# Folding the identity term of the second graph layer into a prepared weight matrix, with a reordering of logits and diffusion work in step 1

A Trainium2 kernel in raw Bass, reviewed for correctness before it was run.

## The reference

~~~python
import numpy as np
import jax
import jax.numpy as jnp
def _softmax(x, axis=-1):
    return jax.nn.softmax(x, axis=axis)
def _gelu(x):
    return jax.nn.gelu(x, approximate=True)
def _silu(x):
    return jax.nn.silu(x)
def _sigmoid(x):
    return jax.nn.sigmoid(x)
def _layernorm(x, axis=-1, eps=1e-05):
    m = jnp.mean(x, axis=axis, keepdims=True)
    v = jnp.var(x, axis=axis, keepdims=True)
    return (x - m) / jnp.sqrt(v + eps)
def _scatter_add(tgt, idx, src, axis=0):
    return tgt.at[idx].add(src)
def _segment_sum(src, seg, n):
    return jax.ops.segment_sum(src, seg, n)
kernel_name = 'mk_adj_preln_d2_adj_r2_98922b'
def setup_inputs(seed: int=0):
    np.random.seed(seed)
    _w = jnp.asarray
    def _rec_inputs():
        import jax
        import jax.numpy as jnp
        _gk = jax.random.key(seed)
        x = 0.5 + 0.2887 * jax.random.normal(jax.random.fold_in(_gk, 1), (2048, 512), jnp.float32)
        _a = jax.random.bernoulli(jax.random.fold_in(_gk, 2), 0.00390625, (2048, 2048))
        _a = jnp.logical_or(_a, jnp.eye(2048, dtype=bool))
        _af = _a.astype(jnp.float32)
        _af = _af * jax.random.uniform(jax.random.fold_in(_gk, 3), (2048, 2048), jnp.float32, 0.05, 1)
        adj = _af
        return (x, adj)
    x, adj = _rec_inputs()
    def _L0_gnn_setup():
        import jax, jax.numpy as jnp
        import numpy as np
        NBITS = 4
        N_NODES = 4096
        IN_F = 512
        OUT_F = 512
        def _act_quant(x, alpha, b):
            n = float(2 ** b - 1)
            xd = x / alpha
            xc = jnp.minimum(xd, 1.0)
            xq = jnp.round(xc * n) / n
            return xq * alpha
        def _weight_quant(w, alpha, b):
            n = float(2 ** b - 1)
            wd = w / alpha
            wc = jnp.clip(wd, -1.0, 1.0)
            wq = jnp.round(jnp.abs(wc) * n) / n * jnp.sign(wc)
            return wq * alpha
        key = jax.random.key(seed)
        k1, k2, k3 = jax.random.split(key, 3)
        stdv = 1.0 / np.sqrt(OUT_F)
        inp = {'input': jax.random.uniform(k1, (N_NODES, IN_F), dtype=jnp.float32), 'adj': jax.random.uniform(k2, (N_NODES, N_NODES), dtype=jnp.float32), 'adj_scaling_factor': jnp.float32(2.0), 'weight': jax.random.uniform(k3, (IN_F, OUT_F), minval=-stdv, maxval=stdv, dtype=jnp.float32), 'wgt_alpha': jnp.float32(3.0), 'act_alpha': jnp.float32(1.0), 'act_alpha2': jnp.float32(1.0)}
        return inp
    _L0_gnn_all = _L0_gnn_setup()
    _L0_gnn_in = {k: v for k, v in _L0_gnn_all.items() if k in ('adj_scaling_factor', 'weight', 'wgt_alpha', 'act_alpha', 'act_alpha2')}
    del _L0_gnn_all
    def _L1_gnn_setup():
        import jax, jax.numpy as jnp
        import numpy as np
        D_IN, D_ATTN, STEPS = (512, 64, 2)
        P_TOP, TAU, LN_EPS = (0.9, 1.0, 1e-05)
        N = 2048
        def _xavier(key, shape):
            fan_in, fan_out = (shape[0], shape[1])
            lim = jnp.sqrt(6.0 / (fan_in + fan_out))
            return jax.random.uniform(key, shape, jnp.float32, -lim, lim)
        def _adj_from_feats(Xa, W1, W2, W3):
            Q = Xa @ W1
            K = Xa @ W3
            logits = Q @ W2 @ K.T / TAU
            n = logits.shape[1]
            order = jnp.argsort(-logits, axis=1)
            vals = jnp.take_along_axis(logits, order, axis=1)
            probs = jax.nn.softmax(vals, axis=1)
            csum = jnp.cumsum(probs, axis=1)
            k_i = jnp.sum(csum < P_TOP, axis=1) + 1
            keep = jnp.arange(n)[None, :] < k_i[:, None]
            masked_sorted = jnp.where(keep, vals, -jnp.inf)
            rows = jnp.arange(n)[:, None]
            masked = jnp.full_like(logits, -jnp.inf).at[rows, order].set(masked_sorted)
            return jax.nn.softmax(masked, axis=1)
        key = jax.random.key(seed)
        ks = jax.random.split(key, 12)
        X = jax.random.normal(ks[0], (N, D_IN), jnp.float32)
        S = jax.random.uniform(ks[1], (N, N), jnp.float32)
        W1 = _xavier(ks[2], (D_IN, D_ATTN))
        W3 = _xavier(ks[3], (D_IN, D_ATTN))
        W2 = _xavier(ks[4], (D_ATTN, D_ATTN))
        U1_0 = _xavier(ks[5], (D_IN, D_IN))
        U1_1 = _xavier(ks[6], (D_IN, D_IN))
        U2_0 = _xavier(ks[7], (D_IN, D_IN))
        U2_1 = _xavier(ks[8], (D_IN, D_IN))
        gamma = jnp.ones((D_IN,), jnp.float32)
        beta = jnp.zeros((D_IN,), jnp.float32)
        return {'X': X, 'S': S, 'W1': W1, 'W2': W2, 'W3': W3, 'U1_0': U1_0, 'U1_1': U1_1, 'U2_0': U2_0, 'U2_1': U2_1, 'gamma': gamma, 'beta': beta}
    _L1_gnn_all = _L1_gnn_setup()
    _L1_gnn_in = {k: v for k, v in _L1_gnn_all.items() if k in ('W1', 'W2', 'W3', 'U1_0', 'U1_1', 'U2_0', 'U2_1', 'gamma', 'beta')}
    del _L1_gnn_all
    return {'x': x, 'adj': adj, 'L0_gnn_adj_scaling_factor': _L0_gnn_in['adj_scaling_factor'], 'L0_gnn_weight': _L0_gnn_in['weight'], 'L0_gnn_wgt_alpha': _L0_gnn_in['wgt_alpha'], 'L0_gnn_act_alpha': _L0_gnn_in['act_alpha'], 'L0_gnn_act_alpha2': _L0_gnn_in['act_alpha2'], 'L1_gnn_W1': _L1_gnn_in['W1'], 'L1_gnn_W2': _L1_gnn_in['W2'], 'L1_gnn_W3': _L1_gnn_in['W3'], 'L1_gnn_U1_0': _L1_gnn_in['U1_0'], 'L1_gnn_U1_1': _L1_gnn_in['U1_1'], 'L1_gnn_U2_0': _L1_gnn_in['U2_0'], 'L1_gnn_U2_1': _L1_gnn_in['U2_1'], 'L1_gnn_gamma': _L1_gnn_in['gamma'], 'L1_gnn_beta': _L1_gnn_in['beta']}
def reference(x, adj, L0_gnn_adj_scaling_factor, L0_gnn_weight, L0_gnn_wgt_alpha, L0_gnn_act_alpha, L0_gnn_act_alpha2, L1_gnn_W1, L1_gnn_W2, L1_gnn_W3, L1_gnn_U1_0, L1_gnn_U1_1, L1_gnn_U2_0, L1_gnn_U2_1, L1_gnn_gamma, L1_gnn_beta):
    import jax
    import jax.numpy as jnp
    def _L0_gnn_ref(input, adj, adj_scaling_factor, weight, wgt_alpha, act_alpha, act_alpha2):
        import jax, jax.numpy as jnp
        import numpy as np
        NBITS = 4
        N_NODES = 4096
        IN_F = 512
        OUT_F = 512
        def _act_quant(x, alpha, b):
            n = float(2 ** b - 1)
            xd = x / alpha
            xc = jnp.minimum(xd, 1.0)
            xq = jnp.round(xc * n) / n
            return xq * alpha
        def _weight_quant(w, alpha, b):
            n = float(2 ** b - 1)
            wd = w / alpha
            wc = jnp.clip(wd, -1.0, 1.0)
            wq = jnp.round(jnp.abs(wc) * n) / n * jnp.sign(wc)
            return wq * alpha
        bit = NBITS
        wb = bit - 1
        mean = jax.lax.stop_gradient(jnp.mean(weight))
        std = jax.lax.stop_gradient(jnp.std(weight, ddof=1))
        w_norm = (weight - mean) / std
        weight_q = _weight_quant(w_norm, wgt_alpha, wb)
        x = _act_quant(input, act_alpha, bit)
        wgt_delta = wgt_alpha / (2 ** (bit - 1) - 1)
        act_delta = act_alpha / (2 ** bit - 1)
        support = jnp.matmul(x / act_delta, weight_q / wgt_delta)
        support = support * act_delta * wgt_delta
        support = jax.nn.relu(support)
        support_q = _act_quant(support, act_alpha2, bit)
        support_delta = act_alpha2 / (2 ** bit - 1)
        output = jnp.matmul(adj / adj_scaling_factor, support_q / support_delta)
        return output * adj_scaling_factor * support_delta
    def _L1_gnn_ref(X, S, W1, W2, W3, U1_0, U1_1, U2_0, U2_1, gamma, beta):
        import jax, jax.numpy as jnp
        import numpy as np
        D_IN, D_ATTN, STEPS = (512, 64, 2)
        P_TOP, TAU, LN_EPS = (0.9, 1.0, 1e-05)
        N = 2048
        def _xavier(key, shape):
            fan_in, fan_out = (shape[0], shape[1])
            lim = jnp.sqrt(6.0 / (fan_in + fan_out))
            return jax.random.uniform(key, shape, jnp.float32, -lim, lim)
        def _adj_from_feats(Xa, W1, W2, W3):
            Q = Xa @ W1
            K = Xa @ W3
            logits = Q @ W2 @ K.T / TAU
            n = logits.shape[1]
            order = jnp.argsort(-logits, axis=1)
            vals = jnp.take_along_axis(logits, order, axis=1)
            probs = jax.nn.softmax(vals, axis=1)
            csum = jnp.cumsum(probs, axis=1)
            k_i = jnp.sum(csum < P_TOP, axis=1) + 1
            keep = jnp.arange(n)[None, :] < k_i[:, None]
            masked_sorted = jnp.where(keep, vals, -jnp.inf)
            rows = jnp.arange(n)[:, None]
            masked = jnp.full_like(logits, -jnp.inf).at[rows, order].set(masked_sorted)
            return jax.nn.softmax(masked, axis=1)
        n = X.shape[0]
        S = S + jnp.eye(n, dtype=X.dtype)
        R = S / jnp.clip(S.sum(axis=1, keepdims=True), 1e-12)
        Z = jnp.zeros_like(X)
        Xf, Xa = (X, X)
        U1s, U2s = ((U1_0, U1_1), (U2_0, U2_1))
        for s in range(STEPS):
            A = _adj_from_feats(Xa, W1, W2, W3)
            Xf = R @ Xf
            Xa = A @ Xa
            Z = Z + (Xf @ U1s[s] + Xa @ U2s[s])
        Y = X + Z
        mu = Y.mean(axis=-1, keepdims=True)
        var = Y.var(axis=-1, keepdims=True)
        return (Y - mu) * jax.lax.rsqrt(var + LN_EPS) * gamma + beta
    h = jnp.maximum(_layernorm(x, axis=-1), 0.0)
    x = x + _L0_gnn_ref(h, adj, L0_gnn_adj_scaling_factor, L0_gnn_weight, L0_gnn_wgt_alpha, L0_gnn_act_alpha, L0_gnn_act_alpha2)
    h = jnp.maximum(_layernorm(x, axis=-1), 0.0)
    x = x + _L1_gnn_ref(h, adj, L1_gnn_W1, L1_gnn_W2, L1_gnn_W3, L1_gnn_U1_0, L1_gnn_U1_1, L1_gnn_U2_0, L1_gnn_U2_1, L1_gnn_gamma, L1_gnn_beta)
    return x
_drawn_inputs = setup_inputs
def setup_inputs(seed=0):
    import zlib
    import numpy as np
    out = dict(_drawn_inputs(seed))
    spreads = {'L1_gnn_gamma': (1.0, 0.2), 'L1_gnn_beta': (0.0, 0.274)}
    factors = {}
    for name, (base, spread) in spreads.items():
        noise = np.random.default_rng([zlib.crc32(name.encode()), seed]).standard_normal(out[name].shape)
        drawn = base * np.exp(spread * noise) if base else spread * noise
        out[name] = jnp.asarray(drawn.astype(out[name].dtype))
    for name, factor in factors.items():
        out[name] = (out[name] * factor).astype(out[name].dtype)
    return out
~~~

## The kernel before

This version passed the check below.

Parts that the change does not touch are left out, as marked.

~~~python
import numpy as np
import concourse.bass as bass
from concourse import mybir
from contextlib import ExitStack
F32, F16, I32 = mybir.dt.float32, mybir.dt.float16, mybir.dt.int32
ALU, ACT, AX = mybir.AluOpType, mybir.ActivationFunctionType, mybir.AxisListType
P = 128
N, D, DA = 2048, 512, 64
T = N // P
KC = D // P
G = 4
NG = T // G
CH = 512
NC = N // CH
ROUND = 12582912.0
EPS = 1e-5
SX, SW, SA, SV = 2.0 ** 10, 2.0 ** 8, 2.0 ** 10, 2.0 ** 8
SE = 2.0 ** 13
E_TOP = 1.001
TOP_P = 0.9
Z_P, PHI_P = (1.3, 1.2816), 0.1755
SEARCH = (4, 4)
E_LOW = 2.0 ** -15
BISECT = 42
NEVER = 0
LOG_N = 11
OVERSHOOT = (1.3, 1.2)
PER_E = 2.0 ** 23 / np.log(2.0)
UNIT = 127 * 2.0 ** 23
CAP, FLOOR = (2.0, 0.5), 15 * np.log(2.0)
SKEW = 0.0430 * 2.0 ** 23
NEAR = 0.75
TINY = 1e-30
ROOT = float(0x1FBD1DF5)
SLACK = 2.0 ** -21
BELOW = float(np.uint32(0xBFFFFFFF).view(np.float32))
ABOVE = float(np.uint32(0x3FFFFFFF).view(np.float32))
WIN = 8
(U, D_, HI, DHI, UP, DP, LO, DLO, DU, DD, WU, WD, R0, R1, S0, S1, B0, B1, F_, TGT, THR, MEAN, MSQ, VAR, SIG, LNU,
 A1, A2, BAD, DEN, FLIP, RS, SIDE, NEXT, SAFE) = range(35)
OPEN = 1
RUN = 4
R_FIRST = 9
R_LATE = 4
R_BEHIND = ((0, 1, 1, 1), (1, 3, 4, 3))
R_HI = 2 * T
R_ALL = R_HI + T
def first_use(s, g):
    return R_FIRST + sum(R_BEHIND[s][:g]) + g * G
def diffusion(s, g):
    first = R_FIRST + sum(R_BEHIND[s][:g]) + s * (T - R_LATE)
    return [divmod(first + j, T) for j in range(R_BEHIND[s][g])]
BANK_USES = [[("r", c + s * (T - R_LATE)) for c in range(R_FIRST)] for s in range(2)]
for _s in range(2):
# ... lines 55 to 58 left out
class Chain:
    def __init__(self, eng, sem, base=0):
        self.eng, self.sem, self.base, self.n = eng, sem, base, 0
    def __call__(self, ins, behind=0):
        self.n += 1
        ins.then_inc(self.sem, 1)
        self.eng.wait_ge(self.sem, self.base + self.n - behind)
    def free(self, ins):
        self.n += 1
        ins.then_inc(self.sem, 1)
def build(nc, x, adjT, scal, w, W1T, W2, W3, U10, U11, U20, U21, gamma, beta, out):
    ctx = ExitStack()
    with ctx:
        def sb(name, shape, dt):
            return ctx.enter_context(nc.sbuf_tensor(name, shape, dt))
        def bank(name):
            return ctx.enter_context(nc.psum_tensor(name, [P, CH], F32))
        def sem(name):
            return ctx.enter_context(nc.semaphore(name))
        def dram(name, shape, dt):
            return nc.dram_tensor(name, shape, dt, kind="Internal").ap()
# ... lines 80 to 86 left out
        XR = sb("XR", [P, T, 2, D], F16)
        VR = sb("VR", [P, T, 2, D], F16)
        x_all = XR[:, :, :, :].rearrange("p t h d -> p t (h d)").bitcast(F32)
        E = sb("E", [P, 2 * G, N], F32)
        Phh = sb("Phh", [P, N], F16)
# ... lines 92 to 94 left out
        AT, ET = turns[:, 0, :, :, :], turns[:, 1, :, :, :]
        WS = sb("WS", [P, N], F32)
        UW = sb("UW", [P, KC, 2, D], F16)
        UV = sb("UV", [P, KC, 2, D], F16)
        AH = sb("AH", [P, T, P], F16)
        WPK = sb("WPK", [P, KC, 2, P], F16)
        gb = sb("gb", [P, 2, D], F32)
        gam, bet = gb[:, 0, :], gb[:, 1, :]
        order = gb[:, :, :].rearrange("p a d -> p (a d)").bitcast(F16)
        XF = sb("XF", [P, D], F32)
        XHL = sb("XHL", [P, 2, D], F16)
        XT = sb("XT", [P, 2, KC, P], F16)
        PKf = sb("PKf", [P, P], F32)
        WF = sb("WF", [P, D], F32)
        UO = sb("UO", [P, D], F32)
        RT = sb("RT", [P, D], F32)
        VHL = sb("VHL", [P, 2, D], F16)
        AD = sb("AD", [P, D], F32)
        ident = sb("ident", [P, P], F16)
        ident32 = sb("ident32", [P, P], F32)
        minus = sb("minus", [P, P], F16)
        minus_e = sb("minus_e", [P, P], F16)
        diag = sb("diag", [P, 2, 2, P], F16)
        id_sw = sb("id_sw", [P, P], F16)
        sc = sb("sc", [P, 32], F32)
        mv = sb("mv", [P, T, 2], F32)
        st6 = sb("st6", [P, 4, 6], F32)
        rstd = sb("rstd", [P, T], F32)
        powc = sb("powc", [P, 2, T], F32)
        rinv = sb("rinv", [P, T], F32)
        rden = sb("rden", [P, 2 * G], F32)
        ls = sb("ls", [P, 2 * G, NC], F32)
        lq = sb("lq", [P, 2 * G, 2], F32)
        tot = sb("tot", [P, 2 * G], F32)
        nmx = sb("nmx", [P, 2 * G], F32)
        g4 = sb("g4", [P, 35, G], F32)
        gi2 = sb("gi2", [P, 4, G], I32)
        squares = sb("squares", [P, N // 2], mybir.dt.bfloat16)
        w8 = sb("w8", [P, G, WIN], F32)
        pre = sb("pre", [P, 3, G, 8 + 1 + WIN], F32)
        ge = sb("ge", [P, G, 1 + WIN], F32)
        h8 = sb("h8", [P, G, WIN], F32)
# ... lines 137 to 139 left out
        ZT = Khl[:, 0, 0:2 * D].bitcast(F32)
        FIN = [(G * b, G * b + G) for b in range(NG - 1)] + [(T - G, T - 1), (T - 1, T)]
# ... lines 142 to 144 left out
        sup = E[:, 0:2, :].rearrange("p a n -> p (a n)").bitcast(F16).rearrange("p (t d) -> p t d", t=T)
        U10p = E[:, 2, :].bitcast(F16).rearrange("p (k h d) -> p k h d", k=KC, h=2)
        U11p = E[:, 3, :].bitcast(F16).rearrange("p (k h d) -> p k h d", k=KC, h=2)
        raw = E[:, 4:6, :]
        misc = E[:, 6, :].rearrange("p (a d) -> p a d", a=4)
# ... lines 150 to 152 left out
        xq = [ET[:, h, :, :].rearrange("p t c -> p (t c)").rearrange("p (t d) -> p t d", t=G) for h in range(2)]
        wq = E[:, 7, 0:N // 2].bitcast(F16).rearrange("p (k d) -> p k d", k=KC)
        w1t = E[0:DA, 7, N // 2:N // 2 + D]
        w2s = E[0:DA, 7, N // 2 + D:N // 2 + D + DA]
        w3s = misc[:, 3, 0:KC * DA].rearrange("p (k d) -> p k d", k=KC)
        w_raw = ET[:, :, :, :].rearrange("p h t c -> p (h t c)").bitcast(F32).rearrange("p (k d) -> p k d", k=KC)
        u_raw = WS[:, :].rearrange("p (k d) -> p k d", k=KC)
        u_parts = (U10p, U11p, UW, UV)
        at_hi = (AT[:, 0, :, :], AH[:, :, :])
        LB = [bank("LB0"), bank("LB1")]
        TB = [bank("TB0"), bank("TB1")]
        AB, RB, XB, UB = bank("AB"), bank("RB"), bank("XB"), bank("UB")
        (s_const, s_ident, s_scal, s_win, s_uin, s_wsmall, s_gb, s_vmean, s_wstat, s_wvar, s_lnvar, s_quantw, s_wscale,
         s_uscaled, s_upart_h, s_upart_l, s_lnpow, s_xq, s_xqT, s_xqTc, s_mm1, s_mm1r, s_sup, s_w12, s_wpk) = [sem(n) for n in (
            "s_const", "s_ident", "s_scal", "s_win", "s_uin", "s_wsmall", "s_gb", "s_vmean", "s_wstat", "s_wvar", "s_lnvar",
            "s_quantw", "s_wscale", "s_uscaled", "s_upart_h", "s_upart_l", "s_lnpow", "s_xq", "s_xqT", "s_xqTc",
            "s_mm1", "s_mm1r", "s_sup", "s_w12", "s_wpk")]
        s_part = sem("s_part")
        s_lifted = sem("s_lifted")
        s_diag, s_diagout = sem("s_diag"), sem("s_diagout")
        s_order = sem("s_order")
        s_raw, s_ah, s_al, s_mm2, s_atout, s_x1, s_x1out, s_var, s_pow = [sem(n) for n in (
            "s_raw", "s_ah", "s_al", "s_mm2", "s_atout", "s_x1", "s_x1out", "s_var", "s_pow")]
        s_xf, s_xh, s_xl, s_xout, s_xT, s_xTh, s_xTs, s_xTc, s_u, s_ue, s_uout, s_v, s_ve, s_vh, s_vl, s_vout, \
            s_pk, s_pkc, s_pklo = [sem(n) for n in (
                "s_xf", "s_xh", "s_xl", "s_xout", "s_xT", "s_xTh", "s_xTs", "s_xTc", "s_u", "s_ue", "s_uout",
                "s_v", "s_ve", "s_vh", "s_vl", "s_vout", "s_pk", "s_pkc", "s_pklo")]
        s_lf, s_lc, s_sq, s_max, s_exp, s_any, s_kept, s_rden = [
            sem(n) for n in ("s_lf", "s_lc", "s_sq", "s_max", "s_exp", "s_any", "s_kept", "s_rden")]
        s_tf, s_eh, s_ts, s_et, s_a = [sem(n) for n in (
            "s_tf", "s_eh", "s_ts", "s_et", "s_a")]
        s_atinh = [sem(f"s_atinh{h}") for h in range(2)]
        s_atinl, s_rh, s_adin, s_r, s_re, s_rsum, s_rout, s_xr, s_vr = [sem(n) for n in (
            "s_atinl", "s_rh", "s_adin", "s_r", "s_re", "s_rsum", "s_rout", "s_xr", "s_vr")]
        s_w, s_wf, s_wh, s_wl = [sem(n) for n in ("s_w", "s_wf", "s_wh", "s_wl")]
        s_zin, s_y, s_yout, s_fvar, s_frs, s_res, s_out = [sem(n) for n in (
            "s_zin", "s_y", "s_yout", "s_fvar", "s_frs", "s_res", "s_out")]
        s_finx, s_finy = ([sem(f"{n}{h}") for h in range(2)] for n in ("s_finx", "s_finy"))
        s_xin = [sem(f"s_xin{b}") for b in range(NG)]
        c_dve, c_act = sem("c_dve"), sem("c_act")
        opened = [s_a, s_et, s_lc, s_sq, s_mm1, s_mm1r, s_y, s_yout, s_pkc, s_pklo, s_re, s_rout,
                  s_wf, s_tf, s_ue, s_uout, s_ve, s_vl, s_vout, s_x1out, s_xl, s_xT, s_xqT, s_xqTc]
        block = ctx.enter_context(nc.Block())
        def weights_src(u):
            return u.rearrange("(k p) d -> p k d", p=P)
        def step_order(s, logits, terms, r_one, r_span, group_start, pairs, last_post):
            logits(s, 0)
            terms(s, 0)
            if s == 0:
                r_one(0, 0)
                r_span(0, 1, 3)
                logits(s, 1)
                r_span(0, 3, R_FIRST)
            else:
                r_one(0, T - R_LATE)
                r_span(0, T - R_LATE + 1, T - 1)
                logits(s, 1)
                r_one(0, T - 1)
                r_one(1, 0)
                r_span(1, 1, R_FIRST - R_LATE)
            for g in range(NG):
                group_start(s, g)
                pairs(s, g)
            if s == 0:
                last_post()
        def bank_of(s, g, c):
            return (AB, RB)[(first_use(s, g) + c) % 2]
        def nothing(s, g):
            pass
        @block.sync
        def _(sp):
            sp.dma_start(w_raw, weights_src(w)).then_inc(s_win, 16)
            sp.dma_start(sc[:, 0:4], scal.partition_broadcast(P)).then_inc(s_scal, 16)
            for b in range(NG):
                sp.dma_start(x_all[:, G * b:G * b + G, :], x[G * P * b:G * P * (b + 1)].rearrange("(t p) d -> p t d", p=P)
                             ).then_inc(s_xin[b], 16)
# ... lines 229 to 231 left out
            def u_in(n):
                if n:
                    sp.wait_ge(s_upart_h, n)
                    sp.wait_ge(s_upart_l, n)
                sp.dma_start(u_raw, weights_src((U10, U11, U20, U21)[n])).then_inc(s_uin, 16)
            u_in(0)
            sp.dma_start(raw[:, 0, :], adjT[0]).then_inc(s_raw, 16)
# ... lines 239 to 302 left out
            def r_store(rs, t, late):
# ... lines 304 to 306 left out
                elif not late:
                    sp.wait_ge(s_vl, t + T + 1 + OPEN)
                    sp.dma_start(v_parts[t], VHL[:, :, :]).then_inc(s_vout, 16)
            def r_done(rs, t, odd, late=False):
                fixed = isinstance(t, int)
                if not fixed or rs == 0 or t + 2 < T:
# ... lines 313 to 317 left out
                r_store(rs, t, late)
            def r_one(rs, t):
                r_done(rs, t, t % 2, t >= T - R_LATE)
                if (rs, t) == (0, T - 1):
# ... lines 322 to 390 left out
            def v_in():
                sp.wait_ge(s_vout, 16 * (T - R_LATE) + OPEN)
                sp.wait_ge(s_u, 2 * T)
                sp.dma_start(XR[:, 0:T - R_LATE, :, :].rearrange("p t h d -> p t (h d)"),
                             v_parts[0:T - R_LATE].rearrange("t p h d -> p t (h d)")).then_inc(s_vr, 16)
# ... lines 396 to 416 left out
            sp.wait_ge(s_out, 16 * len(FIN))
        @block.gpsimd
        def _(pool):
            q = nc.gpsimd
            for x_ in opened:
                pool.sem_inc(x_, OPEN)
            pool.sem_inc(s_diagout, 16)
            q.memset(ident[:, :], 0.0).then_inc(s_ident, 1)
            q.memset(id_sw[:, :], 0.0).then_inc(s_ident, 1)
            q.memset(ident32[:, :], 0.0).then_inc(s_ident, 1)
            q.memset(minus[:, :], 0.0).then_inc(s_ident, 1)
            q.memset(minus_e[:, :], 0.0).then_inc(s_ident, 1)
            pool.wait_ge(s_ident, 5)
            for m, v in ((ident, 1.0), (id_sw, SW), (ident32, 1.0), (minus, -1.0), (minus_e, -1.0 / SE)):
                q.affine_select(out=m[:, :], in_=m[:, :], compare_op=ALU.not_equal, fill=v, base=0,
                                pattern=[[-1, P]], channel_multiplier=1).then_inc(s_ident, 1)
# ... lines 433 to 435 left out
            q.memset(Plz[:, :], 0.0).then_inc(s_const, 1)
            pool.wait_ge(s_const, 3)
            pool.wait_ge(s_wvar, 1)
            q.tensor_tensor(sc[:, 11:12], sc[:, 10:11], powc[:, 0, 0:1], ALU.pow).then_inc(s_wscale, 1)
            q.memset(order[:, 0:1], 1.0).then_inc(s_order, 1)
            for k in range(LOG_N):
                pool.wait_ge(s_order, k + 1)
                q.tensor_scalar(order[:, 2 ** k:2 ** (k + 1)], order[:, 0:2 ** k], 2.0 ** k, None,
                                ALU.add).then_inc(s_order, 1)
            def ln_root(b):
                tiles = slice(G * b, G * b + G)
                pool.wait_ge(s_lnvar, b + 1)
                q.tensor_tensor(rstd[:, tiles], rstd[:, tiles], powc[:, 0, tiles], ALU.pow).then_inc(s_lnpow, 1)
            def u_lo(n):
                pool.wait_ge(s_upart_h, n + 1)
                q.tensor_tensor(u_parts[n][:, :, 1, :], u_raw, u_parts[n][:, :, 0, :],
                                ALU.subtract).then_inc(s_upart_l, 1)
            u_lo(0)
            for b in range(NG):
                ln_root(b)
            pool.wait_ge(s_sup, NG)
            u_lo(1)
            def x_lo(n, halves):
                pool.wait_ge(s_xf, n + 1)
                pool.wait_ge(s_xh, n + 1)
                q.tensor_tensor(halves[:, 1, :], XF[:, :], halves[:, 0, :], ALU.subtract).then_inc(s_xl, 1)
            def pk_lo(n, s, t, before, count):
                i = bass.ts(t, P)
                pool.wait_ge(s_pkc, n + 1 + OPEN)
                pool.wait_ge(before, count + OPEN)
                q.tensor_tensor(Plz[0:DA, i], PKf[0:DA, :], Phh[0:DA, i], ALU.subtract).then_inc(s_pklo, 1)
                pool.wait_ge(s_pklo, 2 * n + 1 + OPEN)
                q.tensor_tensor(Khl[DA:P, s, i], PKf[DA:P, :], Khl[DA:P, s, i], ALU.subtract).then_inc(s_pklo, 1)
                pool.wait_ge(s_pklo, 2 * n + 2 + OPEN)
            def v_lo(m, halves=VHL):
                pool.wait_ge(s_vh, m + 1)
                q.tensor_tensor(halves[:, 1, :], RT[:, :], halves[:, 0, :], ALU.subtract).then_inc(s_vl, 1)
            def of(halves, t):
                return halves[:, bass.ds(t, 1), :, :].rearrange("p o h d -> p (o h) d")
            def l0(t):
                pool.wait_ge(s_var, t + 1)
                q.tensor_tensor(sc[:, 14:15], sc[:, 13:14], powc[:, 0, 0:1], ALU.pow).then_inc(s_pow, 1)
            def l0_tile(t):
                l0(t)
                x_lo(t, of(XR, t))
                v_lo(t - 1, of(VR, t - 1))
                pk_lo(t - 1, 0, t - 1, s_vl, t)
            l0(0)
            x_lo(0, of(XR, 0))
            u_lo(2)
            l0_tile(1)
            u_lo(3)
            with pool.Fori(2, T) as t:
                l0_tile(t)
            pk_lo(T - 1, 0, T - 1, s_vl, T - 1)
            v_lo(T - 1, of(VR, T - 1))
            def r_sum(rs, t, late=False):
                r = t + rs * T
                pool.wait_ge(s_adin, 16 * r + 16)
                pool.wait_ge(s_re, r + 1 + OPEN)
                q.tensor_tensor(RT[:, :], RT[:, :], AD[:, :], ALU.add).then_inc(s_rsum, 1)
                if rs == 0:
                    v_lo(T + r, of(XR, t) if late else VHL)
            def r_one(rs, t):
                r_sum(rs, t, t >= T - R_LATE)
            def r_span(rs, a, b):
                with pool.Fori(a, b) as t:
                    r_sum(rs, t, a >= T - R_LATE)
            def post(t, last=False):
                if last:
                    pk_lo(t + T, 1, t, s_wl, t - OPEN)
                pool.wait_ge(s_wf, t + 1 + OPEN)
                pool.wait_ge(s_wh, t + 1)
                q.tensor_tensor(XHL[:, 1, :], WF[:, :], XHL[:, 0, :], ALU.subtract).then_inc(s_wl, 1)
                if not last:
                    pk_lo(t + T, 1, t, s_wl, t + 1 - OPEN)
            def group_start(s, g):
                if s == 0 and g:
                    post(G * g - 1)
                for rs, t in diffusion(s, g):
                    r_sum(rs, t)
            def pairs(s, g):
                for i in range(G):
                    t = g * G + i
                    if s == 0:
                        if i:
                            post(t - 1)
                        continue
                    pool.wait_ge(s_zin, 16 * t + 16)
                    pool.wait_ge(s_ue, t + 2 * T + 1 + OPEN)
                    q.tensor_tensor(UO[:, :], UO[:, :], ZT, ALU.add).then_inc(s_y, 1)
                    if g == NG - 1:
                        for b in ((i,) if i < G - 1 else (i, i + 1)):
                            pool.wait_ge(s_fvar, b + 1)
                            m = slice(*FIN[b])
                            q.tensor_tensor(frs[:, m], frs[:, m], powc[:, 0, m], ALU.pow).then_inc(s_frs, 1)
            def last_post():
                post(T - 1, True)
            step_order(0, nothing, nothing, r_one, r_span, group_start, pairs, last_post)
            step_order(1, nothing, nothing, r_one, r_span, group_start, pairs, last_post)
        @block.tensor
        def _(pe):
            mm, tr = nc.tensor.matmul, nc.tensor.transpose
            pe.wait_ge(s_ident, 10)
            pe.wait_ge(s_const, 4)
            pe.wait_ge(s_vmean, 1)
            mm(LB[0][:, 0:2], mean_w[:, :], sc[:, 5:7], start=True, stop=True).then_inc(s_wstat, 1)
            pe.wait_ge(s_wsmall, 48)
            for k in range(KC):
                i = mm(LB[1][:, k * DA:(k + 1) * DA], w1t[:, k * P:(k + 1) * P], w2s, start=True, stop=True)
            i.then_inc(s_w12, 1)
            pe.wait_ge(s_quantw, 1)
            banks = (AB, RB)
            def xq_transposed(b, i):
                t = b * G + i
                pe.wait_ge(s_xq, b + 1)
                pe.wait_ge(s_xqTc, max(t - 1, 0) + OPEN)
                for k in range(KC):
                    ins = tr(TB[i % 2][:, :].bitcast(F16)[:, k * P:(k + 1) * P], xq[b % 2][:, i, k * P:(k + 1) * P], ident[:, :])
                ins.then_inc(s_xqT, 1)
            def xq_product(b, i):
                t = b * G + i
                pe.wait_ge(s_xqTc, t + 1 + OPEN)
                pe.wait_ge(s_mm1r, max(t - 1, 0) + OPEN)
                for k in range(KC):
                    ins = mm(banks[i % 2][:, :], XT[:, i % 2, k, :], wq[:, k, :], start=(k == 0), stop=(k == KC - 1))
                ins.then_inc(s_mm1, 1)
            for b in range(NG):
                xq_transposed(b, 0)
                for i in range(1, G):
                    xq_transposed(b, i)
                    xq_product(b, i - 1)
                xq_product(b, G - 1)
            def adj_product_hi(t, h):
                pe.wait_ge(s_ah, t + 1)
                pe.wait_ge(s_x1, t)
                for j in range(T):
                    mm(AB[:, :], turns[:, h, 0, j, :], sup[:, j, :], start=(j == 0), stop=False)
            def adj_product_lo(t, h, n=None):
                pe.wait_ge(s_al, t + 1)
                for j in range(T):
                    if j == T // 4 and n is not None:
                        x_halves_turned(n)
                    mm(AB[:, :], turns[:, h, 1, j, :], sup[:, j, :], start=False, stop=(j == T - 1))
                pe.wait_ge(s_part, t + 1)
                mm(LB[0][:, 0:1], key_sums[:, h, :], powc[:, 1, 0:1], start=True, stop=True).then_inc(s_mm2, 1)
            def three(dst, hi, lo, whi, wlo, first=True, last=True):
                n = 0
                for a, b in ((hi, whi), (lo, whi), (hi, wlo)):
                    for k in range(KC):
                        i = mm(dst, a(k), b(k), start=(first and n == 0), stop=(last and n == 3 * KC - 1))
                        n += 1
                return i
            xh, xl = (lambda k: XT[:, 0, k, :]), (lambda k: XT[:, 1, k, :])
            def turned(bank, src):
                for k in range(KC):
                    i = mm(bank[:, k * P:(k + 1) * P], src(k), ident32[:, :], is_transpose=True,
                           start=(k == 0), stop=(k == KC - 1), skip_group_check=True)
                return i
            def less(bank, hi, unit):
                return mm(bank[:, :], unit[:, :], hi, start=False, stop=True, skip_group_check=True)
            def x_halves_turned(n):
                pe.wait_ge(s_pkc, n + OPEN)
                pe.wait_ge(s_xh, n + 1)
                pe.wait_ge(s_xl, n + 1 + OPEN)
                for h in range(2):
                    for k in range(KC):
                        c = h * KC + k
                        i = tr(XB[:, :].bitcast(F16)[:, c * P:(c + 1) * P],
                               XR[:, bass.ds(n, 1), h, k * P:(k + 1) * P].rearrange("p o d -> p (o d)"), ident[:, :])
                i.then_inc(s_xT, 1)
            def x_turned(n):
                pe.wait_ge(s_pkc, T + OPEN)
                pe.wait_ge(s_wf, n - T + OPEN)
                pe.wait_ge(s_xf, n + 1)
                turned(XB, lambda k: XF[:, k * P:(k + 1) * P]).then_inc(s_xT, 1)
            def x_rest(n):
                pe.wait_ge(s_xTh, n - T + 1)
                less(XB, XT[:, 0, :, :].rearrange("p k c -> p (k c)"), minus).then_inc(s_xTs, 1)
            def pk_product(n, bank):
                three(bank[:, 0:P], lambda k: WPK[:, k, 0, :], lambda k: WPK[:, k, 1, :], xh, xl).then_inc(s_pk, 1)
            def post0(n):
                pe.wait_ge(s_xTc, n + 1)
                pe.wait_ge(s_ue, n + OPEN)
                three(UB[:, :], xh, xl, lambda k: U10p[:, k, 0, :], lambda k: U10p[:, k, 1, :]).then_inc(s_u, 1)
                pe.wait_ge(s_ve, n + OPEN)
                three(RB[:, :], xh, xl, lambda k: U11p[:, k, 0, :], lambda k: U11p[:, k, 1, :]).then_inc(s_v, 1)
                pk_product(n, XB)
            def post0_last(n):
                pe.wait_ge(s_xTc, n + 1)
                pk_product(n, XB)
                pe.wait_ge(s_ue, n + OPEN)
                three(UB[:, :], xh, xl, lambda k: U10p[:, k, 0, :], lambda k: U10p[:, k, 1, :]).then_inc(s_u, 1)
                pe.wait_ge(s_ve, n + OPEN)
                three(RB[:, :], xh, xl, lambda k: U11p[:, k, 0, :], lambda k: U11p[:, k, 1, :]).then_inc(s_v, 1)
            pe.wait_ge(s_sup, NG)
            adj_product_hi(0, 0)
# ... lines 633 to 646 left out
            def logits_chunk(s, gq, t, c):
# ... lines 648 to 655 left out
                mm(LB[c % 2][:, :], Phh[:, bass.ts(t, P)], keys, start=True, stop=False)
                mm(LB[c % 2][:, :], Plz[:, bass.ts(t, P)], keys, start=False, stop=True).then_inc(s_lf, 1)
            def logits(s, g):
                pe.wait_ge(s_pklo, 2 * T * (s + 1) + OPEN)
# ... lines 660 to 664 left out
            def r_products(rs, t, odd, bank, a, b):
                r = t + rs * T
                vs = XR if rs else VR
                if rs and isinstance(t, int) and t == 0 and a == 0:
                    pe.wait_ge(s_vr, 16)
                    pe.wait_ge(s_vl, 2 * T + OPEN)
                for k in range(a, b):
# ... lines 672 to 676 left out
                    if k < R_HI:
                        i = mm(bank[:, :], at_hi[odd][:, j, :], vs[:, j, k % 2, :], start=(k == 0), stop=False)
                    else:
                        i = mm(bank[:, :], AT[:, 1, j, :], vs[:, j, 0, :], start=False, stop=(k == R_ALL - 1))
                    if k == R_HI - 1:
                        i.then_inc(s_rh, 1)
                    if k == R_ALL - 1:
                        i.then_inc(s_r, 1)
            def bank_free(s, c):
# ... lines 686 to 690 left out
                else:
                    pe.wait_ge(s_ue, t + 2 * T + 1 + OPEN)
            def r_one(rs, t):
                if (rs, t) == (0, 0):
                    pe.wait_ge(s_vl, T + OPEN)
# ... lines 696 to 707 left out
            def e_turned(qq, slot, c):
                m = NC * qq + c
                pe.wait_ge(s_kept, qq + 1)
                if m >= 2:
                    pe.wait_ge(s_et, m - 1 + OPEN)
                turned(TB[c % 2], lambda b: E[:, slot, c * CH + b * P:c * CH + (b + 1) * P]).then_inc(s_tf, 1)
            def e_rest(qq, c):
                pe.wait_ge(s_eh, NC * qq + c + 1)
                less(TB[c % 2], ET[:, 0, c * KC:(c + 1) * KC, :].rearrange("p b c -> p (b c)"), minus_e).then_inc(s_ts, 1)
            def terms_product(qq, c, bank):
                xs = XR if qq < T else VR
                tiles = range(c * KC, (c + 1) * KC)
                pe.wait_ge(s_eh, NC * qq + c + 1)
                for j in tiles:
                    for y_ in range(2):
                        mm(bank[:, :], ET[:, 0, j, :], xs[:, j, y_, :], start=(j == 0 and y_ == 0), stop=False)
                pe.wait_ge(s_et, NC * qq + c + 1 + OPEN)
                for j in tiles:
                    i = mm(bank[:, :], ET[:, 1, j, :], xs[:, j, 0, :], start=False, stop=(j == T - 1))
                i.then_inc(s_a, 1)
            def u_product(t):
                n = t + T
                pe.wait_ge(s_ue, n + OPEN)
                pe.wait_ge(s_pkc, n + OPEN)
                mm(UB[:, :], id_sw[:, :], XR[:, t, 0, :], start=True, stop=False)
                mm(UB[:, :], id_sw[:, :], XR[:, t, 1, :], start=False, stop=False)
                pe.wait_ge(s_xTc, n + 1)
                three(UB[:, :], xh, xl, lambda k: UW[:, k, 0, :], lambda k: UW[:, k, 1, :], first=False).then_inc(s_u, 1)
            def w_product(t):
                three(XB[:, :], xh, xl, lambda k: UV[:, k, 0, :], lambda k: UV[:, k, 1, :]).then_inc(s_w, 1)
            def p_and_k(t):
                pe.wait_ge(s_ue, t + T + 1 + OPEN)
                pk_product(t + T, UB)
            def tile(s, g, i):
                t = g * G + i
                qq = t + s * T
                slot, after = t % (2 * G), (t + 1) % (2 * G)
                post, more, ahead = s == 0 and i > 0, i + 1 < G, g + 2 < NG
                c = R_BEHIND[s][g] + i
                bank = bank_of(s, g, c)
                if i == 0:
                    e_rest(qq, 0)
                    e_rest(qq, 1)
                    e_turned(qq, slot, 2)
                bank_free(s, first_use(s, g) + c)
                terms_product(qq, 0, bank)
# ... lines 754 to 787 left out
            def group_start(s, g):
                t, count = G * g, R_BEHIND[s][g]
                carry = s == 0 and g > 0
                if carry:
                    (rs, r), bank = diffusion(s, g)[0], bank_of(s, g, 0)
# ... lines 793 to 816 left out
            def last_post():
                n = 2 * T - 1
                x_turned(n)
                x_rest(n)
                pe.wait_ge(s_ue, n + OPEN)
                pe.wait_ge(s_pkc, n + OPEN)
                pe.wait_ge(s_xTc, n + 1)
                pk_product(n, UB)
                w_product(T - 1)
                pe.wait_ge(s_pkc, n + 1 + OPEN)
                u_product(T - 1)
            step_order(0, logits, nothing, r_one, r_span, group_start, pairs, last_post)
            step_order(1, logits, nothing, r_one, r_span, group_start, pairs, last_post)
        @block.scalar
        def _(act):
            a = nc.scalar.activation
            def u_hi(n):
                act.wait_ge(s_uin, 16 * (n + 1))
                a(u_raw, u_raw, ACT.Copy, scale=SW).then_inc(s_uscaled, 1)
                act.wait_ge(s_uscaled, n + 1)
                a(u_parts[n][:, :, 0, :], u_raw, ACT.Copy).then_inc(s_upart_h, 1)
            def xq_copied(t):
                act.wait_ge(s_xqT, t + 1 + OPEN)
                act.wait_ge(s_mm1, max(t - 1, 0) + OPEN)
                a(XT[:, t % 2, :, :].rearrange("p k c -> p (k c)"),
                  TB[t % 2][:, :].bitcast(F16)[:, 0:D], ACT.Copy).then_inc(s_xqTc, 1)
            def support_out(t):
                act.wait_ge(s_mm1, t + 1 + OPEN)
                a(to_round[:, t, :], (AB, RB)[t % 2][:, :], ACT.Copy, scale=sc[:, 22:23]).then_inc(s_mm1r, 1)
            def support_rounded(b):
                tiles = slice(G * b, G * b + G)
                act.wait_ge(s_lifted, b + 1)
                a(sup[:, tiles, :], to_round[:, tiles, :], ACT.Copy, bias=-ROUND).then_inc(s_sup, 1)
            def adj_hi(t):
                act.wait_ge(s_raw, 16 * t + 16)
                a(turns[:, t % 2, 0, :, :].rearrange("p t c -> p (t c)"), raw[:, t % 2, :], ACT.Copy,
                  scale=SA).then_inc(s_ah, 1)
            u_hi(0)
            adj_hi(0)
# ... lines 856 to 868 left out
            def x_hi(t):
                act.wait_ge(s_xf, t + 1)
                a(XR[:, bass.ds(t, 1), 0, :].rearrange("p o d -> p (o d)"), XF[:, :], ACT.Copy).then_inc(s_xh, 1)
            def xT_halves(n):
                act.wait_ge(s_xT, n + 1 + OPEN)
# ... lines 874 to 889 left out
            def v_hi(t):
                a(VR[:, bass.ds(t, 1), 0, :].rearrange("p o d -> p (o d)"), RT[:, :], ACT.Copy).then_inc(s_vh, 1)
            def post0(t, last=False):
                if last:
                    pk(t, 0, t, XB)
                act.wait_ge(s_u, t + 1)
                act.wait_ge(s_uout, 16 * t + OPEN)
                a(UO[:, :], UB[:, :], ACT.Copy, scale=SV / (SX * SW)).then_inc(s_ue, 1)
                if not last:
                    x_hi(t + 1)
                act.wait_ge(s_v, t + 1)
# ... lines 901 to 903 left out
                v_hi(t)
                if not last:
                    pk(t, 0, t, XB)
            def l0_tile(t):
# ... lines 908 to 945 left out
            def terms(s, g, tiles=range(G)):
                gq = s * NG + g
                for t in tiles:
# ... lines 949 to 952 left out
                    a(E[:, slot, :], E[:, slot, :], ACT.Exp, bias=nmx[:, slot:slot + 1],
                      accum_out=tot[:, slot:slot + 1]).then_inc(s_exp, 1)
            def r_out(rs, t, bank, late=False):
                r = t + rs * T
                act.wait_ge(s_r, r + 1)
# ... lines 958 to 963 left out
                if rs == 0:
                    act.wait_ge(s_rsum, r + 1)
                    if late:
                        act.wait_ge(s_u, 2 * T)
                        a(XR[:, bass.ds(t, 1), 0, :].rearrange("p o d -> p (o d)"), RT[:, :], ACT.Copy).then_inc(s_vh, 1)
                    else:
                        act.wait_ge(s_vout, 16 * t + OPEN)
                        a(VHL[:, 0, :], RT[:, :], ACT.Copy).then_inc(s_vh, 1)
            def r_one(rs, t):
                r_out(rs, t, (AB, RB)[t % 2], t >= T - R_LATE)
            def r_span(rs, a, b):
# ... lines 975 to 988 left out
            def post_out(t):
                n = t + T
                act.wait_ge(s_u, n + 1)
                act.wait_ge(s_uout, 16 * n + OPEN)
                a(UO[:, :], UB[:, :], ACT.Copy, scale=SV / (SX * SW)).then_inc(s_ue, 1)
            def w_out(t):
                act.wait_ge(s_w, t + 1)
# ... lines 996 to 1082 left out
        def _(dve):
# ... lines 1084 to 1095 left out
            NW = D * D
# ... lines 1097 to 1180 left out
            def own_block(t, ct):
# ... lines 1182 to 1185 left out
                v.scalar_tensor_tensor(diag[:, t % 2, 1, :], own, SA, diag[:, t % 2, 0, :], ALU.mult,
                                       ALU.subtract).then_inc(s_diag, 1)
            def layer0(t, last=False):
                ct = Chain(dve, c_dve, t * per0 + base)
                if not last:
# ... lines 1191 to 1477 left out
            for s in range(2):
                SEARCH_N = SEARCH[s]
# ... lines 1480 to 1520 left out
_INS = ["x", "adjT", "scal", "w", "W1T", "W2", "W3", "U10", "U11", "U20", "U21", "gamma", "beta"]
def kernel(x, adj, L0_gnn_adj_scaling_factor, L0_gnn_weight, L0_gnn_wgt_alpha, L0_gnn_act_alpha, L0_gnn_act_alpha2,
# ... lines 1523 to 1536 left out
    args = [nc.dram_tensor(k, arrays[k].shape, _mybir.dt.float32, kind="ExternalInput").ap() for k in _INS]
    out = nc.dram_tensor("out", (T, P, D), _mybir.dt.float32, kind="ExternalOutput").ap()
# ... lines 1539 to 1542 left out
~~~

## The change

The change removes two identity matmuls per tile from `u_product`. The scaled unit matrix is added once to the diagonal blocks of the third U weight (U20) while it still sits in `u_raw`, before it is split into fp16 high and low halves in `UW`. `id_sw` becomes fp32, and a new semaphore `s_unit` holds back the ScalarE split until the add is done. In step 1, `logits(s, 1)` also moves behind `r_one(0, T - 1)`, so that PE has work while the last tile's halves are prepared for the second diffusion.

~~~diff
--- before.py
+++ after.py
@@ -114,9 +114,9 @@
         ident32 = sb("ident32", [P, P], F32)
         minus = sb("minus", [P, P], F16)
         minus_e = sb("minus_e", [P, P], F16)
         diag = sb("diag", [P, 2, 2, P], F16)
-        id_sw = sb("id_sw", [P, P], F16)
+        id_sw = sb("id_sw", [P, P], F32)
         sc = sb("sc", [P, 32], F32)
         mv = sb("mv", [P, T, 2], F32)
         st6 = sb("st6", [P, 4, 6], F32)
         rstd = sb("rstd", [P, T], F32)
@@ -167,8 +167,9 @@
             "s_const", "s_ident", "s_scal", "s_win", "s_uin", "s_wsmall", "s_gb", "s_vmean", "s_wstat", "s_wvar", "s_lnvar",
             "s_quantw", "s_wscale", "s_uscaled", "s_upart_h", "s_upart_l", "s_lnpow", "s_xq", "s_xqT", "s_xqTc",
             "s_mm1", "s_mm1r", "s_sup", "s_w12", "s_wpk")]
         s_part = sem("s_part")
+        s_unit = sem("s_unit")
         s_lifted = sem("s_lifted")
         s_diag, s_diagout = sem("s_diag"), sem("s_diagout")
         s_order = sem("s_order")
         s_raw, s_ah, s_al, s_mm2, s_atout, s_x1, s_x1out, s_var, s_pow = [sem(n) for n in (
@@ -205,10 +206,10 @@
                 r_span(0, 3, R_FIRST)
             else:
                 r_one(0, T - R_LATE)
                 r_span(0, T - R_LATE + 1, T - 1)
+                r_one(0, T - 1)
                 logits(s, 1)
-                r_one(0, T - 1)
                 r_one(1, 0)
                 r_span(1, 1, R_FIRST - R_LATE)
             for g in range(NG):
                 group_start(s, g)
@@ -479,8 +480,14 @@
                 l0(t)
                 x_lo(t, of(XR, t))
                 v_lo(t - 1, of(VR, t - 1))
                 pk_lo(t - 1, 0, t - 1, s_vl, t)
+            def u_unit():
+                pool.wait_ge(s_uscaled, 3)
+                for k in range(KC):
+                    block = u_raw[:, k, k * P:(k + 1) * P]
+                    q.tensor_tensor(block, block, id_sw[:, :], ALU.add).then_inc(s_unit, 1)
+            u_unit()
             l0(0)
             x_lo(0, of(XR, 0))
             u_lo(2)
             l0_tile(1)
@@ -578,13 +585,13 @@
                         x_halves_turned(n)
                     mm(AB[:, :], turns[:, h, 1, j, :], sup[:, j, :], start=False, stop=(j == T - 1))
                 pe.wait_ge(s_part, t + 1)
                 mm(LB[0][:, 0:1], key_sums[:, h, :], powc[:, 1, 0:1], start=True, stop=True).then_inc(s_mm2, 1)
-            def three(dst, hi, lo, whi, wlo, first=True, last=True):
+            def three(dst, hi, lo, whi, wlo):
                 n = 0
                 for a, b in ((hi, whi), (lo, whi), (hi, wlo)):
                     for k in range(KC):
-                        i = mm(dst, a(k), b(k), start=(first and n == 0), stop=(last and n == 3 * KC - 1))
+                        i = mm(dst, a(k), b(k), start=(n == 0), stop=(n == 3 * KC - 1))
                         n += 1
                 return i
             xh, xl = (lambda k: XT[:, 0, k, :]), (lambda k: XT[:, 1, k, :])
             def turned(bank, src):
@@ -728,12 +735,10 @@
             def u_product(t):
                 n = t + T
                 pe.wait_ge(s_ue, n + OPEN)
                 pe.wait_ge(s_pkc, n + OPEN)
-                mm(UB[:, :], id_sw[:, :], XR[:, t, 0, :], start=True, stop=False)
-                mm(UB[:, :], id_sw[:, :], XR[:, t, 1, :], start=False, stop=False)
                 pe.wait_ge(s_xTc, n + 1)
-                three(UB[:, :], xh, xl, lambda k: UW[:, k, 0, :], lambda k: UW[:, k, 1, :], first=False).then_inc(s_u, 1)
+                three(UB[:, :], xh, xl, lambda k: UW[:, k, 0, :], lambda k: UW[:, k, 1, :]).then_inc(s_u, 1)
             def w_product(t):
                 three(XB[:, :], xh, xl, lambda k: UV[:, k, 0, :], lambda k: UV[:, k, 1, :]).then_inc(s_w, 1)
             def p_and_k(t):
                 pe.wait_ge(s_ue, t + T + 1 + OPEN)
@@ -833,8 +838,10 @@
             def u_hi(n):
                 act.wait_ge(s_uin, 16 * (n + 1))
                 a(u_raw, u_raw, ACT.Copy, scale=SW).then_inc(s_uscaled, 1)
                 act.wait_ge(s_uscaled, n + 1)
+                if n == 2:
+                    act.wait_ge(s_unit, KC)
                 a(u_parts[n][:, :, 0, :], u_raw, ACT.Copy).then_inc(s_upart_h, 1)
             def xq_copied(t):
                 act.wait_ge(s_xqT, t + 1 + OPEN)
                 act.wait_ge(s_mm1, max(t - 1, 0) + OPEN)
~~~

## The check

The check is the build for the chip, then a run in the instruction-level simulator with its race detector on. The run must end, and the outputs must be finite and agree with the reference within bounds. The ways it can end:

A. it passes
B. a data race: two accesses to the same memory (SBUF, PSUM or DRAM) that nothing orders, a PSUM bank conflict among them
C. a semaphore race: a wait that different increments can meet, or an increment or clear that is not ordered with a wait and can change what the wait sees
D. deadlock or hang: instructions wait on each other for ever, whether the build finds the cycle, the simulator stops, or the run times out
E. NaN or inf turns up in an output or on the way
F. wrong values: finite, but they differ from the reference by more than the check allows
G. a read of memory that was never written or still holds another tile's data, or an access out of bounds
H. the build refuses the kernel: no space, an operand or instruction that the hardware rules do not allow, or a check of the builder such as low-precision accumulation
I. the chip stops the program with an error

## The review, before the run

**Algebra of the fold (least trusted).** The old `u_product(t)` formed two terms in `UB`.
- The first was `id_sw` times `XR[:, t, 0/1, :]`. The second was `three(..., xh, xl, UW...)`.
- `XR` holds the layer input X. `x_hi` and `x_lo` fill it from `XF` for tiles 0..T-1. `terms_product` reads it as the right operand of A0 for every step-0 row (`xs = XR if qq < T else VR`).
- `XR` is overwritten only after `s_u` reaches 2T, in `v_in`, in the late branch of `r_out` and in the late `v_lo` of `r_sum`. So during `u_product` it is still X.
- `xh`/`xl` are `XT`, and here n = t + T. That content comes from `x_turned(n)`, which turns `XF` after `s_xf` reaches n+1. It also feeds `pk_product(n)`, which builds the step-1 queries and keys. So `XT` holds Xa1 = A0·X.

The old bank was therefore SW·(X + Xa1·U20), matching `Y = X + Z` in the reference. The new weight is SW·(U20 + I), multiplied by Xa1 only. The bank becomes SW·(A0·X + Xa1·U20), and X itself no longer enters Y.

The two agree only if each row of A0 is one-hot on its own index. A0 is a top-0.9 softmax of logits built from independent random `W1`, `W2` and `W3`, so nothing favours the diagonal. Entries of X are of order 1, and A0·X mixes or selects other rows. Y is then off by a sizeable fraction of X, and the final layernorm does not cancel an error that varies by element. Everything stays finite.

**Fold mechanics.** `u_raw` is laid out "(k p) d -> p k d", so `u_raw[:, k, k*P:(k+1)*P]` is the true diagonal block. ScalarE has already scaled by SW, so adding 256 on the diagonal is the right unit. The hi/lo split keeps the precision.

**Order on `u_raw`.**
- ScalarE's in-place scale raises `s_uscaled` to 3, and GpSimd waits `s_uscaled, 3`.
- Four adds raise `s_unit` to 4, and ScalarE waits `s_unit, KC` with KC = 4.
- `u_lo(2)` waits `s_upart_h, 3`, which follows those adds. `u_in(3)` waits for both halves.
- No race found.

**`id_sw` on GpSimd.** It is written by `affine_select` and read later on the same engine. PE waits `s_ident, 10`; its products lead to `s_sup`, and the pool waits `s_sup, NG` before `u_unit`. This is ordered transitively. No visible matmul still takes the fp32 tile.

**Deadlock.** `u_unit()` sits before `l0(0)` on the pool. It hangs if ScalarE runs `x_hi(0)` before `u_hi(2)`, because `XF` needs `s_pow` from `l0(0)`. That ScalarE order is left out. The placement fits an order with `u_hi(2)` first, in which case putting the add after `x_lo(0)` would be what hangs. This is a modest risk. `u_in(2)` needs only `u_lo(1)`, which precedes `u_unit`.

**Step order.** `step_order` is shared, so the engines that use it move `r_one(0, T - 1)` together. Logits go through `LB`, while diffusion uses `AB`/`RB` in the same alternation. `r_one(1, 0)` still waits `s_vr, 16` and `s_vl, 2 * T + OPEN`.

**PSUM.** `three` now always starts at n == 0, so `UB` opens with a clearing matmul. The waits on `s_ue` and `s_pkc` remain ahead of it. `s_u` counts are unchanged, so `v_in`'s wait for 2T still holds.

**Space and builder.** `id_sw` grows from 256 to 512 bytes per partition, and one semaphore is added. Both are small. No visible caller passes the dropped `first`/`last` arguments. The name `block` in `u_unit` is local.

Chances: A 4%, B 1%, C 1%, D 7%, E 1%, F 83%, G 1%, H 2%, I 0%.

Forecast: F

## The result

The version gave wrong values.

~~~text
output 0 (2048, 512): relative error 8.801e-02 (under 2e-2 is asked for); farthest at (427, 481): 2.8126204013824463 for 5.303749084472656
~~~

## The repair

A later version passed the same check. Against the failing version:

~~~diff
--- before.py
+++ after.py
@@ -109,19 +109,19 @@
         UO = sb("UO", [P, D], F32)
         RT = sb("RT", [P, D], F32)
         VHL = sb("VHL", [P, 2, D], F16)
         AD = sb("AD", [P, D], F32)
         ident = sb("ident", [P, P], F16)
         ident32 = sb("ident32", [P, P], F32)
         minus = sb("minus", [P, P], F16)
         minus_e = sb("minus_e", [P, P], F16)
         diag = sb("diag", [P, 2, 2, P], F16)
-        id_sw = sb("id_sw", [P, P], F32)
+        id_sw = sb("id_sw", [P, P], F16)
         sc = sb("sc", [P, 32], F32)
         mv = sb("mv", [P, T, 2], F32)
         st6 = sb("st6", [P, 4, 6], F32)
         rstd = sb("rstd", [P, T], F32)
         powc = sb("powc", [P, 2, T], F32)
         rinv = sb("rinv", [P, T], F32)
         rden = sb("rden", [P, 2 * G], F32)
         ls = sb("ls", [P, 2 * G, NC], F32)
         lq = sb("lq", [P, 2 * G, 2], F32)
@@ -162,19 +162,18 @@
         LB = [bank("LB0"), bank("LB1")]
         TB = [bank("TB0"), bank("TB1")]
         AB, RB, XB, UB = bank("AB"), bank("RB"), bank("XB"), bank("UB")
         (s_const, s_ident, s_scal, s_win, s_uin, s_wsmall, s_gb, s_vmean, s_wstat, s_wvar, s_lnvar, s_quantw, s_wscale,
          s_uscaled, s_upart_h, s_upart_l, s_lnpow, s_xq, s_xqT, s_xqTc, s_mm1, s_mm1r, s_sup, s_w12, s_wpk) = [sem(n) for n in (
             "s_const", "s_ident", "s_scal", "s_win", "s_uin", "s_wsmall", "s_gb", "s_vmean", "s_wstat", "s_wvar", "s_lnvar",
             "s_quantw", "s_wscale", "s_uscaled", "s_upart_h", "s_upart_l", "s_lnpow", "s_xq", "s_xqT", "s_xqTc",
             "s_mm1", "s_mm1r", "s_sup", "s_w12", "s_wpk")]
         s_part = sem("s_part")
-        s_unit = sem("s_unit")
         s_lifted = sem("s_lifted")
         s_diag, s_diagout = sem("s_diag"), sem("s_diagout")
         s_order = sem("s_order")
         s_raw, s_ah, s_al, s_mm2, s_atout, s_x1, s_x1out, s_var, s_pow = [sem(n) for n in (
             "s_raw", "s_ah", "s_al", "s_mm2", "s_atout", "s_x1", "s_x1out", "s_var", "s_pow")]
         s_xf, s_xh, s_xl, s_xout, s_xT, s_xTh, s_xTs, s_xTc, s_u, s_ue, s_uout, s_v, s_ve, s_vh, s_vl, s_vout, \
             s_pk, s_pkc, s_pklo = [sem(n) for n in (
                 "s_xf", "s_xh", "s_xl", "s_xout", "s_xT", "s_xTh", "s_xTs", "s_xTc", "s_u", "s_ue", "s_uout",
                 "s_v", "s_ve", "s_vh", "s_vl", "s_vout", "s_pk", "s_pkc", "s_pklo")]
@@ -475,24 +474,18 @@
                 return halves[:, bass.ds(t, 1), :, :].rearrange("p o h d -> p (o h) d")
             def l0(t):
                 pool.wait_ge(s_var, t + 1)
                 q.tensor_tensor(sc[:, 14:15], sc[:, 13:14], powc[:, 0, 0:1], ALU.pow).then_inc(s_pow, 1)
             def l0_tile(t):
                 l0(t)
                 x_lo(t, of(XR, t))
                 v_lo(t - 1, of(VR, t - 1))
                 pk_lo(t - 1, 0, t - 1, s_vl, t)
-            def u_unit():
-                pool.wait_ge(s_uscaled, 3)
-                for k in range(KC):
-                    block = u_raw[:, k, k * P:(k + 1) * P]
-                    q.tensor_tensor(block, block, id_sw[:, :], ALU.add).then_inc(s_unit, 1)
-            u_unit()
             l0(0)
             x_lo(0, of(XR, 0))
             u_lo(2)
             l0_tile(1)
             u_lo(3)
             with pool.Fori(2, T) as t:
                 l0_tile(t)
             pk_lo(T - 1, 0, T - 1, s_vl, T - 1)
             v_lo(T - 1, of(VR, T - 1))
@@ -580,23 +573,23 @@
                     mm(AB[:, :], turns[:, h, 0, j, :], sup[:, j, :], start=(j == 0), stop=False)
             def adj_product_lo(t, h, n=None):
                 pe.wait_ge(s_al, t + 1)
                 for j in range(T):
                     if j == T // 4 and n is not None:
                         x_halves_turned(n)
                     mm(AB[:, :], turns[:, h, 1, j, :], sup[:, j, :], start=False, stop=(j == T - 1))
                 pe.wait_ge(s_part, t + 1)
                 mm(LB[0][:, 0:1], key_sums[:, h, :], powc[:, 1, 0:1], start=True, stop=True).then_inc(s_mm2, 1)
-            def three(dst, hi, lo, whi, wlo):
+            def three(dst, hi, lo, whi, wlo, first=True, last=True):
                 n = 0
                 for a, b in ((hi, whi), (lo, whi), (hi, wlo)):
                     for k in range(KC):
-                        i = mm(dst, a(k), b(k), start=(n == 0), stop=(n == 3 * KC - 1))
+                        i = mm(dst, a(k), b(k), start=(first and n == 0), stop=(last and n == 3 * KC - 1))
                         n += 1
                 return i
             xh, xl = (lambda k: XT[:, 0, k, :]), (lambda k: XT[:, 1, k, :])
             def turned(bank, src):
                 for k in range(KC):
                     i = mm(bank[:, k * P:(k + 1) * P], src(k), ident32[:, :], is_transpose=True,
                            start=(k == 0), stop=(k == KC - 1), skip_group_check=True)
                 return i
             def less(bank, hi, unit):
@@ -730,20 +723,22 @@
                         mm(bank[:, :], ET[:, 0, j, :], xs[:, j, y_, :], start=(j == 0 and y_ == 0), stop=False)
                 pe.wait_ge(s_et, NC * qq + c + 1 + OPEN)
                 for j in tiles:
                     i = mm(bank[:, :], ET[:, 1, j, :], xs[:, j, 0, :], start=False, stop=(j == T - 1))
                 i.then_inc(s_a, 1)
             def u_product(t):
                 n = t + T
                 pe.wait_ge(s_ue, n + OPEN)
                 pe.wait_ge(s_pkc, n + OPEN)
+                mm(UB[:, :], id_sw[:, :], XR[:, t, 0, :], start=True, stop=False)
+                mm(UB[:, :], id_sw[:, :], XR[:, t, 1, :], start=False, stop=False)
                 pe.wait_ge(s_xTc, n + 1)
-                three(UB[:, :], xh, xl, lambda k: UW[:, k, 0, :], lambda k: UW[:, k, 1, :]).then_inc(s_u, 1)
+                three(UB[:, :], xh, xl, lambda k: UW[:, k, 0, :], lambda k: UW[:, k, 1, :], first=False).then_inc(s_u, 1)
             def w_product(t):
                 three(XB[:, :], xh, xl, lambda k: UV[:, k, 0, :], lambda k: UV[:, k, 1, :]).then_inc(s_w, 1)
             def p_and_k(t):
                 pe.wait_ge(s_ue, t + T + 1 + OPEN)
                 pk_product(t + T, UB)
             def tile(s, g, i):
                 t = g * G + i
                 qq = t + s * T
                 slot, after = t % (2 * G), (t + 1) % (2 * G)
@@ -833,20 +828,18 @@
             step_order(0, logits, nothing, r_one, r_span, group_start, pairs, last_post)
             step_order(1, logits, nothing, r_one, r_span, group_start, pairs, last_post)
         @block.scalar
         def _(act):
             a = nc.scalar.activation
             def u_hi(n):
                 act.wait_ge(s_uin, 16 * (n + 1))
                 a(u_raw, u_raw, ACT.Copy, scale=SW).then_inc(s_uscaled, 1)
                 act.wait_ge(s_uscaled, n + 1)
-                if n == 2:
-                    act.wait_ge(s_unit, KC)
                 a(u_parts[n][:, :, 0, :], u_raw, ACT.Copy).then_inc(s_upart_h, 1)
             def xq_copied(t):
                 act.wait_ge(s_xqT, t + 1 + OPEN)
                 act.wait_ge(s_mm1, max(t - 1, 0) + OPEN)
                 a(XT[:, t % 2, :, :].rearrange("p k c -> p (k c)"),
                   TB[t % 2][:, :].bitcast(F16)[:, 0:D], ACT.Copy).then_inc(s_xqTc, 1)
             def support_out(t):
                 act.wait_ge(s_mm1, t + 1 + OPEN)
                 a(to_round[:, t, :], (AB, RB)[t % 2][:, :], ACT.Copy, scale=sc[:, 22:23]).then_inc(s_mm1r, 1)
~~~

## Which parts matter

Each of these was run through the same check:

- only the part of the repair at lines 118 to 118 (from `id_sw = sb("id_sw", [P, P], F32)`) of the failing version: gave wrong values, as before
- only the part of the repair at lines 484 to 489 (from `def u_unit():`) of the failing version: deadlocked ("DeadlockException: Deadlock detected! / simulate(): machine quiescent with 10 timeline(s) still parked — deadlock: /   core 0 I-15884: parked on SemWait { wait: SyncWait { sync_type: semaphore, id: 132, ant_name: Some("s_ah"), wait_mode: sem_ge_reg, wait_value: None, wait_reg: Some("DVE_tmp_9758") }, receive_overhead_ns: 11 }")
- only the part of the repair at lines 589 to 589 (from `def three(dst, hi, lo, whi, wlo):`) of the failing version: gave wrong values, as before
- only the part of the repair at lines 739 to 843 (from `pe.wait_ge(s_xTc, n + 1)`) of the failing version: was refused by the build ("AssertionError: matmul: lhsT has dtype dt.float32 and rhs dt.float16; when either input is float32 or float32r both must have the same dtype (the compiler back end fails NEFF generation with NCC_IBIR034 "Mixing of 32-bit and non-32-bit Matmult inputs not supported"); tensor_copy one operand into a tile of the other's dtype /   line 216, in step_order: pairs(s, g) /   line 823, in pairs: tile(s, g, i)")
- the repair without its part at lines 118 to 118 (from `id_sw = sb("id_sw", [P, P], F32)`) of the failing version: was refused by the build ("AssertionError: matmul: lhsT has dtype dt.float32 and rhs dt.float16; when either input is float32 or float32r both must have the same dtype (the compiler back end fails NEFF generation with NCC_IBIR034 "Mixing of 32-bit and non-32-bit Matmult inputs not supported"); tensor_copy one operand into a tile of the other's dtype /   line 215, in step_order: pairs(s, g) /   line 816, in pairs: tile(s, g, i)")
- the repair without its part at lines 171 to 171 (from `s_unit = sem("s_unit")`) of the failing version: passed the check

## Why

**Fault.** The fold moves the identity onto the wrong operand. The version before opened each `UB` bank in `u_product(t)` with `mm(UB[:, :], id_sw[:, :], XR[:, t, 0, :], start=True, stop=False)` and the same for half 1. That puts SW times the rows held in `XR` into the bank. The twelve matmuls of `three(..., xh, xl, UW...)` then added XT times U20.

The failing version drops the two identity matmuls. In `u_unit` it adds the SW diagonal to `u_raw` while that tile holds the third U weight (`u_in` picks it from `(U10, U11, U20, U21)[n]`). The identity therefore multiplies whatever `xh` and `xl` carry.

The two forms agree only if `XT` and `XR` hold the same tensor, and in `u_product` they do not.
- `XR` is filled by `x_hi` and `x_lo` in the layer-0 phase, and `terms_product` uses it as the features of step 0. It is X.
- `XT` is read there after `pe.wait_ge(s_xTc, n + 1)` with `n = t + T`. Its content comes from `XF`, which `x_turned(n)` turns into `XB` after `s_xf` reaches n+1. The same `XT` feeds `pk_product(t + T, UB)`, the query and key input of step 1. The reference forms that input from `Xa = A @ Xa`, so `XT` is A0·X.

With the common scale left out:
- reference and old kernel: `UB` = X + A0·X·U20
- failing kernel: `UB` = A0·X·(I + U20) = A0·X + A0·X·U20

The error entering Y is (A0 − I)·X. It is finite and differs by row and column, so the last layernorm cannot remove it. The check reports 8.801e-02 where under 2e-2 is asked, with 2.81 for 5.30 at the farthest place.

**Repair.** It undoes the fold. The two identity matmuls on `XR` return, `three` is called with `first=False` so that its first matmul adds to the bank instead of overwriting it, and `u_unit` with its ScalarE wait goes. This cures the fault: X enters Y again and U20 is plain.

The runs of parts show how the pieces hang together.
- Only line 118 (`id_sw` back to F16), or only `three` given its `first` and `last` back: still wrong, since neither touches the fold.
- Only lines 739 to 843: refused by the build, because F32 `id_sw` meets F16 `XR`. The repair without line 118 is refused for the same reason. The F16 dtype is therefore a needed companion, not the cure.
- Only `u_unit` removed: deadlock. ScalarE's `u_hi` still holds `act.wait_ge(s_unit, KC)` for n == 2, and the only increments of `s_unit` stood in the removed GpSimd code. The parked wait printed is on `s_ah`, which ScalarE's `adj_hi` raises. That fits a stopped ScalarE, though the other parked timelines are not printed.
- The repair without line 171 passed, so the unused semaphore has no bearing.

The repair leaves the moved `r_one(0, T - 1)` in `step_order` where the change put it, and it passes. The reordering is not at fault.

**Not settled.** No run isolates the two matmuls alone. How the size 8.8e-2 divides among A0, gamma and the residual x was not measured. Restoring the matmuls while keeping `u_unit` is not run; by the algebra it would add A0·X on top of X.

## On a chip

The chip would return the same kind of wrong output, silently, because the fault is in which product the kernel asks for and no ordering or checker rule takes part. This rests on the code set against the reference; the Trainium skill's page "TensorE: Matmul & The Clock Gate" says a matmul gives the transposed stationary operand times the moving one, so the dropped pair really did supply SW times `XR`.

## The review in hindsight

The forecast and the cause were right. The deciding step was to ask what `XR` and `XT` each hold at n = t + T. The review identified `XR` from its writers and from `xs = XR if qq < T else VR`, and `XT` from `x_turned(n)` and `pk_product(n)`. From those it wrote the bank before and after the change and set both beside `Y = X + Z`.

Two smaller points. "Y is then off by a sizeable fraction of X" was asserted without an estimate of how far A0 is from the identity, or of how much the layernorm and the residual x dilute the error. The measured 8.801e-02 is about four times the bound, so the forecast held, but the margin was not worked out.

The other doubt, that `u_unit()` before `l0(0)` might hang, depended on a ScalarE order that is left out above. The failing version ran to its end, so that placement did not hang. Its checks that the `s_unit` handshake, the dtype of `id_sw` and the moved `r_one` were harmless in the failing version agree with the outcome; the moved `r_one` also stays in the passing repair.

## What to carry to other kernels

When an added term is folded into a weight as W + I, check that the term is the very tensor the weight multiplies at that point, not an earlier or later state of it; trace both operands to their writers for the actual index used, here `n = t + T`. Write the accumulated sum of the bank before and after the change and set both beside the reference. When backing out such a fold, take the wait, its increments and the operand dtype together: removing only the increments deadlocked here, and restoring the matmuls without the dtype was refused by the build.
